# A change to a kernel

A Trainium2 kernel in raw Bass. Each change is traced through the code before it is run; then its result is given, and at the end why.

## The inputs

From the reference program:

~~~python
kernel_name = 'mk_cond_seq_d4_seqx_r8_e497c7'
~~~

The reference program's inputs, by name, type and shape:

~~~text
x: float32 [4, 256, 128]
cond_1024: float32 [4, 128]
mask_BxSxSx11_ik0: int32 [4, 256, 256, 11]
L0_cond_W_mod: float32 [128, 768]
L0_cond_b_mod: float32 [768]
L0_cond_W_qkv: float32 [128, 3072]
L0_cond_W_out: float32 [1024, 128]
L0_cond_b_out: float32 [128]
L0_cond_W1: float32 [128, 512]
L0_cond_b1: float32 [512]
L0_cond_W2: float32 [512, 128]
L0_cond_b2: float32 [128]
L1_cond_W_self: float32 [128, 256]
L1_cond_b_self: float32 [128]
L1_cond_w_bias: float32 [11]
L1_cond_b_bias: float32 []
L1_cond_Wq: float32 [2, 128, 128]
L1_cond_bq: float32 [2, 128]
L1_cond_Wk: float32 [2, 128, 128]
L1_cond_bk: float32 [2, 128]
L1_cond_Wout: float32 [2, 16, 8, 128]
L1_cond_bout: float32 [2, 128]
L2_cond_ln_g: float32 [128]
L2_cond_ln_b: float32 [128]
L2_cond_Wg: float32 [128, 128]
L2_cond_bg: float32 [128]
L2_cond_Wb: float32 [128, 128]
L2_cond_bb: float32 [128]
L2_cond_Wqkv: float32 [384, 128]
L2_cond_bqkv: float32 [384]
L2_cond_Wp: float32 [128, 128]
L2_cond_bp: float32 [128]
L2_cond_W1: float32 [512, 128]
L2_cond_b1: float32 [512]
L2_cond_W2: float32 [128, 512]
L2_cond_b2: float32 [128]
L3_cond_Wqkv: float32 [128, 384]
L3_cond_Wproj: float32 [128, 128]
L3_cond_bproj: float32 [128]
L3_cond_W1: float32 [128, 512]
L3_cond_b1: float32 [512]
L3_cond_W2: float32 [512, 128]
L3_cond_b2: float32 [128]
L3_cond_g1: float32 [128]
L3_cond_be1: float32 [128]
L3_cond_g2: float32 [128]
L3_cond_be2: float32 [128]
L3_cond_Wada: float32 [128, 768]
L3_cond_bada: float32 [768]
~~~

## The kernel

This version passes the check below. Parts that the changes do not touch are left out, as marked.

~~~python
import math
from contextlib import ExitStack
import concourse.bass as bass
from concourse import mybir
ALU = mybir.AluOpType
ACT = mybir.ActivationFunctionType
AX_X = mybir.AxisListType.X
F32 = mybir.dt.float32
BF16 = mybir.dt.bfloat16
I32 = mybir.dt.int32
B, T, D = 4, 256, 128
PB = 2
NT = T // 128
TOK = PB * T
TILES = PB * NT
H = 16
# ... lines 17 to 24 left out
W0_COLS = dict(mod=6 * D, v=H * DH0, out=8 * D, w1=FF, w2=FF)
W1_COLS = dict(self_v=D, self_q=D, q=2 * D, k=2 * D, out=2 * D)
W2_COLS = dict(gamma=D, beta=D, q=D, k=D, v=D)
W3_COLS = dict(q=D, k=D, v=D, w1=FF, w2=FF, ada=6 * D)
VEC_COLS = dict(mods=14, b_out0=1, b2_0=1, b1_0=4, b_self=1, bq1=2, bk1=2, bout1=2,
                ln_g=1, ln_b=1, bq2=1, bk2=1, bp=1, bproj=1, b2_3=1, b1_3=4, g1=1, be1=1, g2=1, be2=1, cond=4)
def columns(widths):
    at, out = 0, {}
    for name, n in widths.items():
        out[name] = (at, at + n)
        at += n
    return out, at
W0_AT, W0_N = columns(W0_COLS)
W1_AT, W1_N = columns(W1_COLS)
W2_AT, W2_N = columns(W2_COLS)
W3_AT, W3_N = columns(W3_COLS)
VEC_AT, VEC_N = columns(VEC_COLS)
(SC0A, SH0A, G0A, GB0A, SC0B, SH0B, G0B, GB0B, SC2, SH2, G2, GB2,
 SC3A, SH3A, G3A, GB3A, SC3B, SH3B, G3B, GB3B) = range(20)
# ... lines 44 to 50 stand in the diff
PT_RING = 3
EXP_LN_SET = "natural_log_exp_and_others"
GELU_SET = "gelu_and_others"
PARTS = 3
SLOTS = PARTS * PARTS
HEADS_PER_O = {0: 2, 2: 4, 3: 4}
EXP_SCALE = {0: float(DH0) ** -0.5, 2: 1.0, 3: float(DH) ** -0.5}
L1_UNITS = 2 * NT
# ... lines 59 to 72 stand in the diff
O_BASE = {a: sum(H // HEADS_PER_O[x[0]] for x in ATTENTIONS[:n]) for n, a in enumerate(ATTENTIONS)}
LN_ORDER = ("0a", "0b", "2a", "2b", "3a", "3b")
X_BEFORE = {"0a": 0, "0b": 1, "2a": 3, "2b": 4, "3a": 5, "3b": 6}
H_AFTER = {"0a": 1, "0b": 2, "2a": 3, "3a": 4, "3b": 5}
X_AFTER = {("project", 0): 1, ("mlp", 0): 2, "layer1": 3, ("project", 2): 4, "2b": 5, ("project", 3): 6, ("mlp", 3): 7}
def schedule():
    order, ticks, ended = [], {}, {}
    step = 0
    def tick(phase):
        order.append(phase)
        ticks[phase] = ticks.get(phase, 0) + 1
        if ticks[phase] == TICKS[phase[0]]:
            ended[phase] = step
    def can_start(phase):
        name = phase[0]
        if name == "gv":
# ... lines 89 to 101 stand in the diff
            phase = next((p for p in LIGHT if p not in ended), None)
            if phase and (phase in ticks or can_start(phase)):
                tick(phase)
        step += 1
    return order
def walk(phases):
    going = {}
    for phase in SCHEDULE:
        if phase not in going:
            name, *args = phase
            going[phase] = phases[name](*args) if name in phases else iter(())
        next(going[phase], None)
def mT_step_of(group):
    return GH * (group + 1) + 1
def mT_step(i):
    return next((g for g in range(GROUPS) if mT_step_of(g) == i), None)
SCHEDULE = schedule()
def s_plan():
    plan = []
    def gv(b):
        for n in range(H // 2):
            plan.append(("G", n, b))
            yield
        for t in range(NT):
            plan.extend([("V by act", t, b), ("V by dve", t, b)])
            yield
    def attention(*a):
        for i in range(STEPS):
            if i < H:
# ... lines 131 to 136 stand in the diff
S_PLAN = s_plan()
S_BANK_OF = {key: n % 2 for n, key in enumerate(S_PLAN)}
def o_at(layer, i):
    v, n = i - O_LAG, HEADS_PER_O[layer]
    return v // n if 0 <= v < H and v % n == n - 1 else None
def work_plan():
    plan = []
    def norm(name, b):
        plan.append(("tok", name, b))
        for _ in range(4):
            yield
        plan.append(("fm", name, b))
        yield
    def project(layer, b):
        plan.append(("proj", layer, b))
        yield
    def mlp(layer, b):
# ... lines 154 to 158 left out
    def layer1(b):
        plan.append(("nz", b))
        yield
        yield
        plan.append(("sf", b))
        yield
        yield
        plan.extend([("q1", b), ("k1", b)])
        yield
        plan.append(("v1", b))
        yield
        yield
        for i in range(L1_UNITS + L1_LAG):
            if 0 <= i - 5 < L1_UNITS:
                plan.append(("y1", i - 5, b))
            if i < L1_UNITS:
                plan.append(("s1", i, b))
            if 0 <= i - 4 < L1_UNITS:
                plan.append(("wT", i - 4, b))
            yield
    def qkv(layer, b):
        plan.extend([("qk", layer, b), ("v", layer, b)])
        yield
    walk(dict(norm=norm, project=project, mlp=mlp, layer1=layer1, qkv=qkv))
    return {key: n for n, key in enumerate(plan)}
WORK = work_plan()
def cond_seq_kernel(nc, x_t, adj, w0, wqk0, w1, w2, w3, wp2, wproj3, vecs, rows, out_t):
    with ExitStack() as ctx:
# ... lines 187 to 205 left out
        sel = sb("sel", [128, GH, 128], BF16)
# ... lines 207 to 248 left out
        nz = sb("nz", [1, PB, T])
# ... lines 250 to 255 left out
        negm = sb("negm", [128, 2, NT, GH])
# ... lines 257 to 261 left out
        aff = sb("aff", [128, L1_UNITS, H, NG])
        amax = sb("amax", [128, L1_UNITS, H])
        asum = sb("asum", [128, L1_UNITS, H])
        arec = sb("arec", [128, L1_UNITS, H])
# ... lines 266 to 281 left out
        def col(at, name, i=0, n=1):
            return vec[:, VEC_AT[name][0] + i:VEC_AT[name][0] + i + n]
        with nc.Block() as block:
# ... lines 285 to 301 left out
            def _(pool):
                done = [0]
                def step(ins):
# ... lines 305 to 309 left out
                step(nc.gpsimd.memset(ident[:], 0.0))
                step(nc.gpsimd.affine_select(out=ident[:], in_=ident[:], compare_op=ALU.not_equal, fill=1.0, base=0,
                                             pattern=[[-1, 128]], channel_multiplier=1))
                nc.gpsimd.tensor_copy(identb[:], ident[:]).then_inc(consts, 1)
                step(nc.gpsimd.memset(sel[:], 0.0))
                for part in range(2):
                    step(nc.gpsimd.affine_select(out=sel[:], in_=sel[:], compare_op=ALU.not_equal, fill=1.0,
                                                 base=-GH * part, pattern=[[-1, GH], [0, 128]], channel_multiplier=1))
                step(nc.gpsimd.memset(mask_qk[:], 0.0))
                step(nc.gpsimd.memset(mask_kq[:], 0.0))
                step(nc.gpsimd.affine_select(out=mask_qk[:], in_=mask_qk[:], compare_op=ALU.is_ge, fill=MASKED, base=0,
                                             pattern=[[-1, 128]], channel_multiplier=1))
                step(nc.gpsimd.affine_select(out=mask_kq[:], in_=mask_kq[:], compare_op=ALU.is_ge, fill=MASKED, base=0,
                                             pattern=[[1, 128]], channel_multiplier=-1))
                step(nc.gpsimd.memset(mask1[:], 1.0))
                step(nc.gpsimd.affine_select(out=mask1[:], in_=mask1[:], compare_op=ALU.is_ge, fill=0.0, base=0,
                                             pattern=[[-DH, H], [0, NG]], channel_multiplier=1))
                step(nc.gpsimd.affine_select(out=mask1[:], in_=mask1[:], compare_op=ALU.is_ge, fill=0.0, base=DH - 1,
                                             pattern=[[DH, H], [0, NG]], channel_multiplier=-1))
                m2v = mask2[:, :, :].rearrange("p c (h g) -> p c h g", g=DH)
                step(nc.gpsimd.memset(mask2[:], 1.0))
                step(nc.gpsimd.affine_select(out=m2v, in_=m2v, compare_op=ALU.is_ge, fill=0.0, base=0,
                                             pattern=[[128, 4], [-32, H], [0, DH]], channel_multiplier=1))
                step(nc.gpsimd.affine_select(out=m2v, in_=m2v, compare_op=ALU.is_ge, fill=0.0, base=31,
# ... lines 334 to 350 left out
            def _(dve):
                done = [0]
                def step(ins):
# ... lines 354 to 358 left out
                step(nc.vector.tensor_scalar(silu[:, 1, :], silu[:, 0, :], 1.0, None, ALU.add))
                step(nc.vector.reciprocal(silu[:, 2, :], silu[:, 1, :]))
# ... lines 361 to 363 left out
                step(nc.vector.tensor_tensor(raw[:, :, :], psum[:, 2, 0:14 * B].rearrange("p (c b) -> p c b", b=B),
# ... lines 365 to 367 left out
                def block_mods(base, sc, sh, gate, bias):
# ... lines 369 to 371 left out
                    step(nc.vector.tensor_scalar(mod(base + 3), raw[:, gate, :], bias, None, ALU.mult))
# ... lines 373 to 376 left out
                for sc, g, be in ((SC3A, "g1", "be1"), (SC3B, "g2", "be2")):
                    step(nc.vector.scalar_tensor_tensor(out=mod(sc + 1), in0=mod(sc), scalar=col(0, be), in1=mod(sc + 1),
                                                        op0=ALU.mult, op1=ALU.add))
                    step(nc.vector.tensor_scalar(mod(sc), mod(sc), col(0, g), None, ALU.mult))
# ... lines 381 to 383 left out
                step(nc.vector.memset(mod(G2), 1.0))
                step(nc.vector.tensor_scalar(mod(GB2), mod(G2), col(0, "bp"), None, ALU.mult))
# ... lines 386 to 455 left out
        pairsum_ready = loop_sem("pairsum_ready")
# ... lines 457 to 462 left out
        nz_ready = by_batch("nz_ready")
# ... lines 464 to 483 left out
        def bank(key):
            return psum[:, W_BANK + slot(key), :]
        def wait_full(eng, key):
            eng.wait_ge(work_full[slot(key)], WORK[key] // 2 + 1)
        read_by = {}
        in_order = list(WORK)
        def wait_free(pe, key):
            if WORK[key] >= 2:
                signal, value = read_by[in_order[WORK[key] - 2]]
# ... lines 493 to 503 left out
        with nc.Fori(0, B // PB) as it:
            with nc.Block() as block:
                @block.sync
                def _(sp):
# ... lines 508 to 522 left out
                                sp.dma_start(scratch[b, p].rearrange("s f t -> f s t"), parts[:, b, p]
                                             ).then_inc(part_in_dram[b][p], 16)
                            for p in range(PARTS):
                                sp.wait_ge(part_in_dram[b][p], 16 * (a + 1))
                                for s in range(2):
                                    by_head = scratch[b, p, s].rearrange("(h d) t -> d h t", d=DH)
                                    for o in range(PARTS):
                                        n = PARTS * p + o if s == 0 else PARTS * o + p
                                        sp.dma_start(stacks[DH * n:DH * n + DH, b, s], by_head
                                                     ).then_inc(stack_ready[b], 16)
                    for b in range(PB):
                        sp.wait_ge(x_ready[b], X_AFTER["mlp", 3])
                        sp.dma_start(out_t[it * PB + b], xT[:, b, :]).then_inc(out_stored, 16)
                    sp.wait_ge(out_stored, 16 * PB)
                @block.gpsimd
                def _(pool):
                    sums = [0]
# ... lines 540 to 545 stand in the diff
                                if u >= 2:
                                    pool.wait_ge(pt_used, u - 1)
                                nc.gpsimd.tensor_tensor(pairsum[:, u % 2, q0:T], pt[:, u % PT_RING, q0:T],
                                                        pt[:, u % PT_RING, T:2 * T - q0], ALU.add
                                                        ).then_inc(pairsum_ready, 1)
                                sums[0] = u + 1
                            yield
                    def norm(name, b):
                        if name != "0b":
                            return
                        pool.wait_ge(pt_used, U_BASE[0, b] + H)
                        for n in range(4):
                            yield
                            pool.wait_ge(pairsum_ready, sums[0])
                            nc.gpsimd.memset(big[64:128, b, n * H * T // 4:(n + 1) * H * T // 4], 0.0
                                             ).then_inc(stack_zero[b], 1)
                            pool.wait_ge(stack_zero[b], n + 1)
                    def layer1(b):
                        for _ in range(7):
                            yield
                        for i in range(L1_UNITS + 4):
                            if i < L1_UNITS:
                                pool.wait_ge(aff_masked[b], i + 1)
                                if i == 0:
                                    pool.wait_ge(cond_step[b], 7)
                                t, d = i // 2, i % 2
                                bias = bias1[:, b, d, t * NG:(t + 1) * NG].unsqueeze(1).broadcast_to([128, H, NG])
                                nc.gpsimd.tensor_tensor(aff[:, i], aff[:, i], bias, ALU.add).then_inc(aff_biased[b], 1)
                            w = i - 1
                            if 0 <= w < L1_UNITS:
                                pool.wait_ge(amax_ready[b], w + 1)
                                pool.wait_ge(aff_biased[b], w + 1)
                                nc.gpsimd.tensor_tensor(aff[:, w], aff[:, w],
                                                        amax[:, w, :].unsqueeze(2).broadcast_to([128, H, NG]),
                                                        ALU.subtract).then_inc(aff_shifted[b], 1)
                            w = i - 3
                            if 0 <= w < L1_UNITS:
                                pool.wait_ge(arec_ready[b], w + 1)
                                if w >= 2:
                                    wait_full(pool, ("wT", w - 2, b))
                                nc.gpsimd.tensor_tensor(wgt[:, w % 2, :, 0:NG], aff[:, w],
                                                        arec[:, w, :].unsqueeze(2).broadcast_to([128, H, NG]),
                                                        ALU.mult).then_inc(wgt_ready[b], 1)
                            yield
                    walk(dict(attention=attention, norm=norm, layer1=layer1))
                @block.scalar
                def _(act):
                    def norm(name, b):
# ... lines 594 to 601 left out
                    def gv(b):
                        act.wait_ge(h_ready[b], 1)
                        nc.scalar.copy(hTb[:, b], hT[:, b]).then_inc(hb_ready[b], 1)
                        for n in range(H // 2):
                            yield
                            act.wait_ge(g_ready[b], n + 1)
                            nc.scalar.copy(gTb[:, b, 2 * n:2 * n + 2], gT[:, b, 2 * n:2 * n + 2]).then_inc(gb_ready[b], 1)
                        for t in range(NT):
                            act.wait_ge(v_full[b], 2 * t + 1)
                            nc.scalar.copy(v0[:, b, t, 0:512], s_bank("V by act", t, b)).then_inc(v_by_act[b], 1)
                            yield
                    def attention(layer, b):
                        width = NT * T if layer != 3 else T + 128
                        for i in range(STEPS):
                            g = mT_step(i)
                            if g is not None:
                                at = G_BASE[layer, b] + g
# ... lines 619 to 624 stand in the diff
                                if u >= PT_RING:
                                    act.wait_ge(pt_used, u - PT_RING + 1)
                                nc.scalar.activation(pt[:, u % PT_RING, 0:width], psum[:, ST_BANK + u % 2, 0:width],
                                                     ACT.Exp, scale=EXP_SCALE[layer]).then_inc(pt_ready, 1)
                            o = o_at(layer, i)
                            if o is not None:
                                o += O_BASE[layer, b]
                                act.wait_ge(pt_used, U_BASE[layer, b] + i - O_LAG + 1)
                                if o >= 2:
                                    act.wait_ge(o_done, o - 1)
                                nc.scalar.activation(rden[:, o % 2, :], psum[:, O_BANK + o % 2, T:2 * T],
                                                     ACT.Ln).then_inc(lnsum_ready, 1)
                                act.wait_ge(lnsum_ready, o + 1)
                                nc.scalar.activation(rden[:, o % 2, :], rden[:, o % 2, :], ACT.Exp, scale=-1.0,
                                                     bias=(lnd if layer == 2 else zero)[:, 0:1]).then_inc(rden_ready, 1)
                            yield
                    def mlp(layer, b):
                        yield
                        nc.scalar.preload_act_table_set(GELU_SET)
                        for c in range(FC):
# ... lines 645 to 647 left out
                            nc.scalar.activation(ff[:, b, c, :], bank(key)[:, (c % 2) * T:(c % 2 + 1) * T], ACT.Gelu,
                                                 bias=col(0, "b1_0" if layer == 0 else "b1_3", c)
                                                 ).then_inc(ff_ready[b], 1)
                            read_by[key] = (ff_ready[b], done)
                        nc.scalar.preload_act_table_set(EXP_LN_SET)
                    def layer1(b):
                        for _ in range(3):
                            yield
                        wait_full(act, ("sf", b))
                        nc.scalar.activation(sfT[:, b], bank(("sf", b))[:, 0:T], ACT.Identity, bias=col(0, "b_self")
                                             ).then_inc(sf_ready[b], 1)
                        read_by["sf", b] = (sf_ready[b], 1)
                        yield
                        yield
                        wait_full(act, ("q1", b))
                        for d in range(2):
                            nc.scalar.activation(q1T[:, b, d], bank(("q1", b))[:, d * T:(d + 1) * T], ACT.Identity,
                                                 bias=bq1s[:, d:d + 1], scale=float(DH) ** -0.5
                                                 ).then_inc(q1_ready[b], 1)
                        read_by["q1", b] = (q1_ready[b], 2)
                        yield
                        yield
                        for i in range(L1_UNITS + 4):
                            w = i - 2
                            if 0 <= w < L1_UNITS:
                                act.wait_ge(aff_shifted[b], w + 1)
                                nc.scalar.activation(aff[:, w], aff[:, w], ACT.Exp).then_inc(aff_exp[b], 1)
                            w = i - 4
                            if 0 <= w < L1_UNITS:
                                key = ("wT", w, b)
                                wait_full(act, key)
                                if w >= 2:
                                    wait_full(act, ("y1", w - 2, b))
                                nc.scalar.copy(wT[:, b, w % 2, :], bank(key)).then_inc(wT_ready[b], 1)
                                read_by[key] = (wT_ready[b], w + 1)
                            yield
                    def qkv(layer, b):
# ... lines 685 to 688 left out
                        for s, name in enumerate("qk"):
                            nc.scalar.activation(parts[:, b, 0, s], bank(key)[:, s * T:(s + 1) * T], ACT.Identity,
# ... lines 691 to 697 left out
                    walk(dict(norm=norm, gv=gv, attention=attention, mlp=mlp, layer1=layer1, qkv=qkv))
                @block.vector
                def _(dve):
# ... lines 701 to 708 left out
                    def gated(key, b, gate, x_updates):
                        wait_full(dve, key)
                        dve.wait_ge(xb_ready[b], xbs[b])
                        nc.vector.scalar_tensor_tensor(out=xT[:, b], in0=bank(key)[:, 0:T], scalar=mod(gate, b),
                                                       in1=xb[:, b], op0=ALU.mult, op1=ALU.add
                                                       ).then_inc(x_ready[b], 1)
                        read_by[key] = (x_ready[b], x_updates)
                    def norm(name, b):
# ... lines 717 to 722 left out
                        for t in range(NT):
                            nc.vector.bn_stats(stats[:, b, t, :], bank(tok)[:, t * 128:(t + 1) * 128]
# ... lines 725 to 732 left out
                        for t in range(NT):
                            nc.vector.tensor_scalar(xn[:, b, t, :], bank(tok)[:, t * 128:(t + 1) * 128],
                                                    mv[:, b, t, 0:1], rstd[:, b, t:t + 1], ALU.subtract, ALU.mult
                                                    ).then_inc(xn_ready[b], 1)
                        read_by[tok] = (xn_ready[b], NT * (n + 1))
# ... lines 738 to 743 left out
                        if name == "2b":
                            dve.wait_ge(xb_ready[b], xbs[b])
                            nc.vector.scalar_tensor_tensor(out=xT[:, b], in0=bank(fm)[:, 0:T], scalar=mod(sc, b),
                                                           in1=xb[:, b], op0=ALU.mult, op1=ALU.add
                                                           ).then_inc(x_ready[b], 1)
                            read_by[fm] = (x_ready[b], X_AFTER["2b"])
                        else:
                            nc.vector.tensor_scalar(hT[:, b], bank(fm)[:, 0:T], mod(sc, b), mod(sc + 1, b),
                                                    ALU.mult, ALU.add).then_inc(h_ready[b], 1)
                            read_by[fm] = (h_ready[b], H_AFTER[name])
                        yield
                    def gv(b):
# ... lines 756 to 764 left out
                    def attention(layer, b):
                        for i in range(STEPS):
                            if i < H:
                                u = U_BASE[layer, b] + i
                                at = G_BASE[layer, b] + i // GH
                                g, j = at % 2, i % GH
                                bk = s_bank("s", u)
                                dve.wait_ge(s_full, u + 1)
                                if layer == 3:
                                    nc.vector.tensor_reduce(negm[:, g, 0, j:j + 1], bk[:, 0:128], AX_X, ALU.max,
                                                            negate=True)
                                    ins = nc.vector.tensor_reduce(negm[:, g, 1, j:j + 1], bk[:, 128:384], AX_X,
                                                                  ALU.max, negate=True)
                                else:
                                    ins = nc.vector.tensor_reduce(negm[:, g, :, j], bk.rearrange("p (q k) -> p q k", q=NT),
                                                                  AX_X, ALU.max, negate=True)
                                ins.then_inc(max_done, 1)
                                if j == GH - 1:
                                    dve.wait_ge(max_done, u + 1)
                                    if at >= 2:
                                        dve.wait_ge(mT_full, at - 1)
                                    hi, lo = m2[:, g, :, 0:GH], m2[:, g, :, GH:2 * GH]
# ... lines 787 to 792 stand in the diff
                                o += O_BASE[layer, b]
                                dve.wait_ge(rden_ready, o + 1)
                                nc.vector.tensor_tensor(oT[:, b, c, :], psum[:, O_BANK + o % 2, 0:T],
                                                        rden[:, o % 2, :], ALU.mult).then_inc(o_done, 1)
                            yield
                    def project(layer, b):
                        yield
                        gated(("proj", layer, b), b, {0: G0A, 2: G2, 3: G3A}[layer], X_AFTER["project", layer])
                    def mlp(layer, b):
# ... lines 802 to 822 stand in the diff
                        dve.wait_ge(cond_step[b], 4)
                        nc.vector.tensor_scalar(keep1[:, b], cond1[:, b], 0.0, None, ALU.is_gt).then_inc(cond_step[b], 1)
                        dve.wait_ge(cond_step[b], 5)
                        nc.vector.tensor_scalar(cond1[:, b], keep1[:, b], 1.0, -NEG, ALU.subtract, ALU.mult
                                                ).then_inc(cond_step[b], 1)
                        dve.wait_ge(cond_step[b], 6)
# ... lines 829 to 834 stand in the diff
                                              sfT[:, b, 0:NG].unsqueeze(1).broadcast_to([128, 4, NG])
                                              ).then_inc(sfrep_ready[b], 1)
                        nc.vector.tensor_scalar(sfb[:, b], sfT[:, b], bout1[:, 0:1], None, ALU.add
                                                ).then_inc(sfrep_ready[b], 1)
                        yield
                        wait_full(dve, ("k1", b))
                        for d in range(2):
                            src = bank(("k1", b))[:, d * NG:(d + 1) * NG].unsqueeze(1)
                            nc.vector.scalar_tensor_tensor(out=kbd[:, b, d].rearrange("p (h m) -> p h m", h=H),
                                                           in0=src.broadcast_to([128, H, NG]), scalar=col(0, "bk1", d),
                                                           in1=mask1[:], op0=ALU.add, op1=ALU.mult
                                                           ).then_inc(kbd_ready[b], 1)
                        read_by["k1", b] = (kbd_ready[b], 2)
                        yield
                        wait_full(dve, ("v1", b))
                        for d in range(2):
                            src = bank(("v1", b))[:, d * D:(d + 1) * D].unsqueeze(1)
                            nc.vector.tensor_tensor(vbd[:, b, d], src.broadcast_to([128, 4, D]), mask2[:], ALU.mult
                                                    ).then_inc(vbd_ready[b], 1)
                        read_by["v1", b] = (vbd_ready[b], 2)
                        yield
                        for i in range(L1_UNITS + L1_LAG):
                            w = i - 5
                            if 0 <= w < L1_UNITS:
# ... lines 859 to 864 left out
                                nc.vector.tensor_tensor(sfb[:, b, t * 128:(t + 1) * 128], bank(key)[:, 0:128],
                                                        sfb[:, b, t * 128:(t + 1) * 128], ALU.add).then_inc(y1_sum[b], 1)
                                read_by[key] = (y1_sum[b], w + 1)
                            if i < L1_UNITS:
# ... lines 869 to 871 left out
                                nc.vector.tensor_tensor(aff[:, i], bank(("s1", i, b))[:, 0:H * NG].rearrange(
                                    "p (h m) -> p h m", h=H), keep, ALU.mult).then_inc(aff_masked[b], 1)
                                read_by["s1", i, b] = (aff_masked[b], i + 1)
                            w = i - 1
                            if 0 <= w < L1_UNITS:
# ... lines 877 to 879 left out
                            if 0 <= w < L1_UNITS:
# ... lines 881 to 885 left out
                        dve.wait_ge(y1_sum[b], L1_UNITS)
                        nc.vector.scalar_tensor_tensor(out=xT[:, b], in0=sfb[:, b], scalar=0.0, in1=xT[:, b],
                                                       op0=ALU.max, op1=ALU.add).then_inc(x_ready[b], 1)
                    def qkv(layer, b):
# ... lines 890 to 894 left out
                        for s, name in enumerate("qk"):
                            nc.vector.scalar_tensor_tensor(out=rest[:, b, s], in0=bank(qk)[:, s * T:(s + 1) * T],
                                                           scalar=col(0, f"b{name}2") if layer == 2 else zero[:, 0:1],
                                                           in1=parts[:, b, 0, s], op0=ALU.add, op1=ALU.subtract
                                                           ).then_inc(rest_ready[b], 1)
                        read_by[qk] = (rest_ready[b], 2 * (a + 1))
                        wait_full(dve, v)
                        for t in range(NT):
                            src = bank(v)[:, t * D:(t + 1) * D].rearrange("p (h d) -> p h d", h=H)
                            if layer == 2:
                                ins = nc.vector.tensor_tensor(vpad[:, b, t, :, 0:DH], src,
                                                              bv2[:, :].rearrange("p (h d) -> p h d", h=H), ALU.add)
                            else:
                                ins = nc.vector.tensor_copy(vpad[:, b, t, :, 0:DH], src)
                            ins.then_inc(vpad_ready[b], 1)
                        read_by[v] = (vpad_ready[b], NT * (a + 1))
                        yield
                        yield
                        dve.wait_ge(part2_ready[b], a + 1)
                        nc.vector.tensor_tensor(parts[:, b, 2], rest[:, b], parts[:, b, 1], ALU.subtract
# ... lines 915 to 921 stand in the diff
                        ins.then_inc(work_full[slot(key)], 1)
                    def norm(name, b):
                        n = LN_ORDER.index(name)
                        if n:
                            pe.wait_ge(x_ready[b], X_BEFORE[name])
                        else:
                            pe.wait_ge(x_loaded[b], 16)
                        key = ("tok", name, b)
                        wait_free(pe, key)
                        for t in range(NT):
                            ins = nc.tensor.transpose(bank(key)[:, t * 128:(t + 1) * 128], xT[:, b, t * 128:(t + 1) * 128],
                                                      ident[:])
                        done(ins, key)
                        for _ in range(4):
                            yield
                        key = ("fm", name, b)
                        wait_free(pe, key)
                        pe.wait_ge(xn_ready[b], NT * (n + 1))
                        for t in range(NT):
                            ins = nc.tensor.transpose(bank(key)[:, t * 128:(t + 1) * 128], xn[:, b, t, :], ident[:])
                        done(ins, key)
                        yield
                    def gv(b):
# ... lines 945 to 959 left out
                    def attention(layer, b):
# ... lines 961 to 990 left out
                        def scores_t(h):
                            u = u_base + h
                            g, j = g_base + h // GH, h % GH
# ... lines 994 to 1029 left out
                            for k in range(NT):
                                lhs = v0[:, b, k, h * DH0:(h + 1) * DH0] if layer == 0 else vpad[:, b, k, h, :]
                                q0 = k * 128 if layer == 3 else 0
                                nc.tensor.matmul(bk[at:at + m, q0:T], lhs, weights[:, k * T:(k + 1) * T - q0],
                                                 start=(k == 0), stop=(k == NT - 1))
                            q0 = 128 if layer == 3 else 0
                            if q0:
                                nc.tensor.matmul(bk[at:at + m, T:T + q0], ones[:, 0:m], weights[:, 0:q0],
                                                 start=True, stop=True)
                            pe.wait_ge(pairsum_ready, u + 1)
                            ins = nc.tensor.matmul(bk[at:at + m, T + q0:2 * T], ones[:, 0:m], pairsum[:, u % 2, q0:T],
                                                   start=True, stop=True)
                            ins.then_inc(pt_used, 1)
                        if layer != 0:
                            pe.wait_ge(stack_ready[b], 16 * 2 * SLOTS * (1 if layer == 2 else 2))
                        for i in range(STEPS):
                            if i < H:
# ... lines 1047 to 1052 stand in the diff
                                values(i - PV_LAG)
                            yield
                    def project(layer, b):
                        chunks = H // HEADS_PER_O[layer]
                        key = ("proj", layer, b)
                        wait_free(pe, key)
                        pe.wait_ge(o_done, O_BASE[layer, b] + chunks)
                        w = (w0s[:, W0_AT["out"][0]:W0_AT["out"][1]].rearrange("p (c n) -> p c n", c=8) if layer == 0
                             else wpad[layer])
                        for c in range(chunks):
                            ins = nc.tensor.matmul(bank(key)[:, 0:T], w[:, c, :], oT[:, b, c, :],
                                                   start=(c == 0), stop=(c == chunks - 1))
                        done(ins, key)
                        yield
                    def mlp(layer, b):
                        ws, at = (w0s, W0_AT) if layer == 0 else (w3s, W3_AT)
                        pe.wait_ge(h_ready[b], H_AFTER["0b" if layer == 0 else "3b"])
                        for n in range(2):
                            key = ("ff", layer, n, b)
                            wait_free(pe, key)
                            for c in range(2):
                                w = at["w1"][0] + (2 * n + c) * 128
                                ins = nc.tensor.matmul(bank(key)[:, c * T:(c + 1) * T], ws[:, w:w + 128], hT[:, b],
# ... lines 1076 to 1081 left out
                        for c in range(FC):
                            pe.wait_ge(ff_ready[b], c + 1 + (FC if layer else 0))
                            ins = nc.tensor.matmul(bank(key)[:, 0:T], ws[:, at["w2"][0] + c * 128:at["w2"][0] + (c + 1) * 128],
# ... lines 1085 to 1087 left out
                    def layer1(b):
# ... lines 1089 to 1091 left out
                        pe.wait_ge(x_ready[b], X_AFTER["mlp", 0])
                        wait_free(pe, ("nz", b))
                        done(nc.tensor.matmul(bank(("nz", b))[0:1, 0:T], ones[:, 0:1], xT[:, b], start=True, stop=True),
                             ("nz", b))
# ... lines 1096 to 1099 left out
                        nc.tensor.matmul(bank(key)[:, 0:T], w1("self_v"), xT[:, b], start=True, stop=False)
                        pe.wait_ge(nz_ready[b], 1)
                        done(nc.tensor.matmul(bank(key)[:, 0:T], qw[:, b, :], nz[:, b], start=False, stop=True), key)
# ... lines 1103 to 1107 left out
                        for d in range(2):
                            ins = nc.tensor.matmul(bank(key)[:, d * T:(d + 1) * T], w1("q", d), sfT[:, b],
# ... lines 1110 to 1113 left out
                        for d in range(2):
                            ins = nc.tensor.matmul(bank(key)[:, d * NG:(d + 1) * NG], w1("k", d), sfT[:, b, 0:NG],
# ... lines 1116 to 1121 left out
                        for d in range(2):
                            ins = nc.tensor.matmul(bank(key)[:, d * D:(d + 1) * D], sfrep[:, b].rearrange("p h m -> p (h m)"),
# ... lines 1124 to 1127 left out
                        for i in range(L1_UNITS + L1_LAG):
                            w = i - 5
                            if 0 <= w < L1_UNITS:
# ... lines 1131 to 1135 left out
                                for c in range(4):
                                    ins = nc.tensor.matmul(bank(key)[:, 0:128], vbd[:, b, d, c, :],
# ... lines 1138 to 1140 left out
                            if i < L1_UNITS:
# ... lines 1142 to 1147 left out
                                done(nc.tensor.matmul(bank(key)[:, 0:H * NG], q1T[:, b, d, t * 128:(t + 1) * 128],
                                                      kbd[:, b, d], start=True, stop=True), key)
                            w = i - 4
                            if 0 <= w < L1_UNITS:
# ... lines 1152 to 1154 left out
                                for c in range(4):
                                    ins = nc.tensor.transpose(bank(key)[:, c * 128:(c + 1) * 128],
# ... lines 1157 to 1160 left out
                    def qkv(layer, b):
# ... lines 1162 to 1165 left out
                        for s, name in enumerate("qk"):
                            ins = nc.tensor.matmul(bank(key)[:, s * T:(s + 1) * T], ws[:, at[name][0]:at[name][1]], hT[:, b],
# ... lines 1168 to 1171 left out
                        for t in range(NT):
                            ins = nc.tensor.matmul(bank(key)[:, t * D:(t + 1) * D], hT[:, b, t * 128:(t + 1) * 128],
# ... lines 1174 to 1176 left out
                    walk(dict(norm=norm, gv=gv, attention=attention, project=project, mlp=mlp, layer1=layer1, qkv=qkv))
# ... lines 1178 to 1226 left out
~~~

## The check

Each version is built for the chip and then run in the instruction-level simulator with its race detector on. The run must end, and the outputs must be finite and agree with the reference within bounds. A version can fail by a data race, a semaphore race, a deadlock, NaN or inf, wrong values, a read of memory that it has not written, or a refusal by the build. The simulator fills memory that was never written with NaN and refuses most reads of bytes that still belong to an earlier tile.

## Change 1, to the kernel above

~~~diff
--- before.py
+++ after.py
@@ -44,7 +44,7 @@
 MODS = 20
 GH = 4
 GROUPS = H // GH
-ST_LAG = GH + 3
+ST_LAG = GH + 2
 PV_LAG = ST_LAG + 2
 O_LAG = PV_LAG + 1
 STEPS = H + O_LAG + 1
@@ -59,14 +59,14 @@
 L1_LAG = 5
 HEAVY = [("gv", 0), ("attention", 0, 0), ("gv", 1), ("attention", 0, 1), ("attention", 2, 0), ("attention", 2, 1),
          ("attention", 3, 0), ("attention", 3, 1)]
-LIGHT = [("norm", "0a", 0), ("norm", "0a", 1)]
+LIGHT = [("norm", "0a", 0), ("norm", "0a", 1), ("edges", 0), ("edges", 1)]
 for _layer, _steps in ((0, (("project", 0), ("norm", "0b"), ("mlp", 0), ("layer1",), ("norm", "2a"), ("qkv", 2))),
                        (2, (("project", 2), ("norm", "2b"), ("norm", "3a"), ("qkv", 3))),
                        (3, (("project", 3), ("norm", "3b"), ("mlp", 3)))):
     LIGHT += [(*p, b) for b in range(PB) for p in _steps]
-TICKS = dict(norm=6, gv=H // 2 + NT + 1, attention=STEPS, project=2, mlp=4, layer1=7 + L1_UNITS + L1_LAG + 1, qkv=5)
-STACK_STEPS = 6
-LIGHT_TICKS = 2
+TICKS = dict(norm=6, edges=8, gv=H // 2 + NT + 1, attention=2 * STEPS, project=2, mlp=4, layer1=7 + L1_UNITS + L1_LAG + 1, qkv=5)
+STACK_TICKS = 16
+LIGHT_TICKS = 1
 ATTENTIONS = [p[1:] for p in HEAVY if p[0] == "attention"]
 U_BASE = {a: H * n for n, a in enumerate(ATTENTIONS)}
 G_BASE = {a: GROUPS * n for n, a in enumerate(ATTENTIONS)}
@@ -89,13 +89,13 @@
             return ("norm", "0a", phase[1]) in ended
         if name == "attention":
             layer, b = phase[1:]
-            return ticks.get(("gv", b), 0) >= 2 if layer == 0 else ended.get(("qkv", layer, b), step) + STACK_STEPS <= step
+            return ticks.get(("gv", b), 0) >= 2 if layer == 0 else ended.get(("qkv", layer, b), step) + STACK_TICKS <= step
         return name != "project" or ("attention", *phase[1:]) in ended
     while len(ended) < len(HEAVY) + len(LIGHT):
         before = None
         for phase in HEAVY:
             if phase not in ended and (phase in ticks or (can_start(phase) and (
-                    before is None or before[0] == "gv" or ticks.get(before, 0) > mT_step_of(GROUPS - 1)))):
+                    before is None or before[0] == "gv" or ticks.get(before, 0) > 2 * mT_step_of(GROUPS - 1)))):
                 tick(phase)
             before = phase
         for _ in range(LIGHT_TICKS):
@@ -131,6 +131,7 @@
                 plan.append(("s", U_BASE[a] + i))
             if mT_step(i) is not None:
                 plan.append(("mT", G_BASE[a] + mT_step(i)))
+            yield
             yield
     walk(dict(gv=gv, attention=attention))
     return plan
@@ -540,6 +541,7 @@
                     def attention(layer, b):
                         q0 = 128 if layer == 3 else 0
                         for i in range(STEPS):
+                            yield
                             if 0 <= i - ST_LAG < H:
                                 u = U_BASE[layer, b] + i - ST_LAG
                                 pool.wait_ge(pt_ready, u + 1)
@@ -619,6 +621,7 @@
                                 act.wait_ge(mT_full, at + 1)
                                 nc.scalar.copy(mT[:, at % 2, :], s_bank("mT", at)[:, 0:T // 2].bitcast(BF16)
                                                ).then_inc(mT_ready, 1)
+                            yield
                             if 0 <= i - ST_LAG < H:
                                 u = U_BASE[layer, b] + i - ST_LAG
                                 act.wait_ge(st_full, u + 1)
@@ -787,6 +790,7 @@
                                     nc.vector.tensor_copy(hi, negm[:, g]).then_inc(negm_hi, 1)
                                     dve.wait_ge(negm_hi, at + 1)
                                     nc.vector.tensor_tensor(lo, negm[:, g], hi, ALU.subtract).then_inc(m2_ready, 1)
+                            yield
                             o = o_at(layer, i)
                             if o is not None:
                                 c = o
@@ -802,21 +806,18 @@
                         for _ in range(3):
                             yield
                         gated(("y", layer, b), b, {0: G0B, 3: G3B}[layer], X_AFTER["mlp", layer])
-                    def layer1(b):
+                    def edges(b):
                         adj_m = [adj_s[:, b, d].rearrange("p i (m l) -> p (i m) l", l=NL) for d in range(2)]
                         wb = wbias[:, 0:NL].unsqueeze(1).broadcast_to([128, NT * NG, NL])
                         dve.wait_ge(adj_loaded[b], 16 * 2 * NT)
                         for d in range(2):
+                            yield
                             nc.vector.tensor_tensor(adj_w[:, b, d], adj_m[d], wb, ALU.mult).then_inc(adjw_ready[b], 1)
-                        yield
-                        wait_full(dve, ("nz", b))
-                        nc.vector.tensor_scalar(nz[:, b], bank(("nz", b))[0:1, 0:T], 0.0, None, ALU.not_equal
-                                                ).then_inc(nz_ready[b], 1)
-                        read_by["nz", b] = (nz_ready[b], 1)
                         for d in range(2):
+                            yield
                             nc.vector.tensor_reduce(cond1[:, b, d], adj_m[d], AX_X, ALU.add).then_inc(cond_step[b], 1)
-                        yield
                         for d in range(2):
+                            yield
                             dve.wait_ge(adjw_ready[b], d + 1)
                             nc.vector.tensor_reduce(vb1[:, b, d], adj_w[:, b, d], AX_X, ALU.add).then_inc(cond_step[b], 1)
                         yield
@@ -829,6 +830,15 @@
                         nc.vector.scalar_tensor_tensor(out=bias1[:, b], in0=vb1[:, b], scalar=wbias[:, NL:NL + 1],
                                                        in1=cond1[:, b], op0=ALU.add, op1=ALU.add
                                                        ).then_inc(cond_step[b], 1)
+                        yield
+                    def layer1(b):
+                        yield
+                        wait_full(dve, ("nz", b))
+                        nc.vector.tensor_scalar(nz[:, b], bank(("nz", b))[0:1, 0:T], 0.0, None, ALU.not_equal
+                                                ).then_inc(nz_ready[b], 1)
+                        read_by["nz", b] = (nz_ready[b], 1)
+                        yield
+                        yield
                         yield
                         dve.wait_ge(sf_ready[b], 1)
                         nc.vector.tensor_copy(sfrep[:, b, :, 0:NG],
@@ -915,7 +925,8 @@
                                                 ).then_inc(part3_ready[b], 1)
                     nc.vector.tensor_copy(mods[:], mods_all[:, :, bass.ds(it * PB, PB)]).then_inc(mods_ready, 1)
                     nc.vector.tensor_copy(qw[:], qw_all[:, bass.ds(it * PB, PB), :]).then_inc(mods_ready, 1)
-                    walk(dict(norm=norm, gv=gv, attention=attention, project=project, mlp=mlp, layer1=layer1, qkv=qkv))
+                    walk(dict(norm=norm, gv=gv, attention=attention, project=project, mlp=mlp, edges=edges,
+                              layer1=layer1, qkv=qkv))
                 @block.tensor
                 def _(pe):
                     def done(ins, key):
@@ -1047,6 +1058,7 @@
                                 scores(i)
                             if mT_step(i) is not None:
                                 shift_rows(mT_step(i))
+                            yield
                             if 0 <= i - ST_LAG < H:
                                 scores_t(i - ST_LAG)
                             if 0 <= i - PV_LAG < H:
~~~

### Trace

1. Hunks in order.
- `ST_LAG` 7→6; by derivation `PV_LAG` 8, `O_LAG` 9, `STEPS` 26.
- `LIGHT` gains two `edges` phases. `TICKS` gains `edges=8` and `attention=2 * STEPS` (52). `STACK_TICKS` is 16, `LIGHT_TICKS` 1.
- `can_start` uses the new name; the overlap threshold becomes `2 * mT_step_of(GROUPS - 1)` = 34.
- `s_plan` attention: a second yield per step (S banks).
- Pool, ACT, DVE and PE attention: one more yield per step, at the top in Pool, mid-step in the others.
- DVE `layer1` loses the adj_w/cond1/vb1/keep1/bias1 work to `edges`, which is added to DVE's `walk`; nz stays.

2. Does each attention generator yield 52 times, and does each tick hold matching halves? Pool: `yield`, body, `yield`: 2×26. ACT: the mT copy, `yield`, exp and o work, `yield`. DVE: max and m2, `yield`, o, `yield`. PE: scores and shift_rows, `yield`, scores_t and values, `yield`. The 52nd `next` stops at the last yield after the second half of step 25, and no code follows it. `s_plan` appends "s" and "mT" and then yields twice, so both keys fall in the first half, exactly where PE calls `scores(i)` and `shift_rows`. The order of S_PLAN therefore equals PE's order of issue, which is what bank alternation rests on.

3. Is mT ready with the shorter lag? `mT_step_of` gives 5, 9, 13, 17. scores_t(h) is at step h+6. Group 0: the transpose and ACT's copy are in the first half of step 5; scores_t(0) is in the second half of step 6. Group 1: 9 against scores_t(4) at 10. Group 3: 17 against scores_t(12) at 18. The producing tick is always earlier, so a PE wait on mT_ready cannot block its own producer.

4. Is mT overwritten while in use? `mT[:, at % 2, :]` for group 2 is copied at step 13 after `act.wait_ge(mT_full, at + 1)`. Its old content, group 0, was last used by scores_t(3) at step 9. PE issued that before the step-13 transpose that raises mT_full, and the Trainium skill's TensorE page says matmuls start and complete in program order. The slot is free when mT_full arrives.

5. The pt ring, u = i−6. ACT's exp at step i waits `pt_used` ≥ u−2, which is values(u−3), at step u+5 = i−1: earlier. Pool at step i waits `pt_used` ≥ u−1, values(u−2), at step u+6 = i, second half; that one needs pairsum_ready u−1, from Pool two steps before. No circle. First trip: u=0 has no ring wait. Middle: u=8 at step 14, exp waits for values(5), step 13. Last: u=15 at step 21, values(15) at step 23, o at step 24, inside 26. The PV−ST and O−PV gaps are as they were.

6. The rden and O side. `o_at` for layer 0 completes chunk o at v=2o+1, step 2o+10; ACT waits `pt_used`, from PE at step 2o+9. DVE's oT product is in the same second half, after ACT's rden_ready. Chunk o+2 starts at v=2o+4, step 2o+12, after the DVE read of step 2o+10. PE's own bank wait is among lines left out; the tick order gives it nothing later to wait for.

7. Could two attentions overlap so that u goes out of order? The next starts once the previous has ticked more than 34, so 35: the first half of step 17 is done, including the last mT. In that same schedule step the new one does scores(0), after the old since HEAVY lists it first. New scores_t(0) at step 6 coincides with old step 23; old scores_t(15) was step 21. New values(0) at step 8 is old step 25; old values(15) was 23, and old o was 24. For attention (0,1), `gv` 1 must reach two ticks first, so the new one starts at old tick 36: an odd offset. New scores_t(0), tick index 13, meets old index 48, step 24 first half; new values(0), index 17, comes after old has ended. Still ordered, so counters based on U_BASE stay monotonic.

8. Does `gv` keep ahead? attention(0,b) starts at gv tick 2, when ACT has run its gTb copy n=0. Heads are consumed one per two ticks and gTb pairs are made one per tick. v0 is done by about gv tick 11, and values(0) is attention tick 18. More slack than before.

9. Does the schedule terminate? `LIGHT` runs in sequence; norm 0a for both batches is first, which both gv need. edges has no start condition. qkv(2,b) ends, and 16 steps later attention(2,b) may start; with no qkv ended, `step + 16 <= step` is false. project waits on attention ended, that is 52 ticks, which TICKS gives. All phases end.

10. edges by hand on DVE. Yields: two before adj_w, two before cond1, two before vb1, one before the cond chain, one at the end: eight, equal to `edges=8`. Tick 1 waits adj_loaded; ticks 2 and 3 write adj_w; 4 and 5 cond1; 6 and 7 vb1 after `wait_ge(adjw_ready[b], d + 1)`; tick 8 the chain. cond_step counts 2+2=4, then 5, 6, 7, each awaited before the dependent operation. Unlisted engines get `iter(())` and `next(..., None)`.

11. Do the consumers still see this data? Pool reads bias1 after `pool.wait_ge(cond_step[b], 7)`. DVE's own `wait_ge(cond_step[b], 5)` covers keep1, which it later uses as a mask. edges(b) precedes layer1(b) in LIGHT, so neither can wait on later work.

12. layer1's tick alignment: the DVE yields before sfrep were four (after adj_w, nz/cond1, vb1, chain); now one before nz, then three. sfrep follows the fourth yield again, and later ticks keep step with work_plan. nz still waits `wait_full` and sets `read_by["nz", b]`. WORK has no edges keys, and LIGHT order among work keys is unchanged, so work-bank slots keep their parity.

13. Could early `dve.wait_ge(adj_loaded[b], 16 * 2 * NT)` block? The four loads are issued in sync lines left out, as are any aliases of adj_w or cond1 with other storage. The printed stack DMAs wait on parts, and nothing printed puts adj loads behind them. wbias is a loop-invariant weight whose load is not shown either.

14. Pool's norm "0b" still waits `pt_used` ≥ U_BASE[0,b]+16 and its own `sums[0]`; project(0,b) and hence attention(0,b) ended earlier. No new wait ahead of its producer.

15. Weighing: no race, deadlock or miscount follows from printed lines. The riskiest new access is bias1, cond1 and adj_w written early, during layer-0 attention; `pool.wait_ge(cond_step[b], 7)` closes the read side, and adj_loaded closes the input. What remains is the unseen loading order and storage sharing. The forecast is that the version passes.

Verdict before the run: it passes the check (chance of passing: 85 in 100).

### Result

The version passed the check.

## Why change 1 passed

A near version failed with a data race:

~~~text
RaceCondition: Serialization hazard (Pool instruction with Q7 core 4 writing SBUF partitions 64-79 then Pool instruction with Q7 core 0 writing SBUF partitions 64-79): the earlier instruction is Pool instruction #80 and engine Pool is only synchronized with Pool instructions through #78 when the current instruction issues; two Q7 cores both reading, or both writing, the same 16 SBUF partitions at the same time can corrupt data and hang the Pool engine (seen on trn2 hardware). Make the Pool engine wait for the earlier instruction's completion before it issues the current one.
Earlier instruction:
[cut]
~~~

From that version to this one (the hunks that bear on the fault; 8 others are left out):

~~~diff
--- before.py
+++ after.py
@@ -45,5 +45,5 @@
 GH = 4
 GROUPS = H // GH
-ST_LAG = GH + 3
+ST_LAG = GH + 2
 PV_LAG = ST_LAG + 2
 O_LAG = PV_LAG + 1
@@ -60,11 +60,11 @@
 HEAVY = [("gv", 0), ("attention", 0, 0), ("gv", 1), ("attention", 0, 1), ("attention", 2, 0), ("attention", 2, 1),
          ("attention", 3, 0), ("attention", 3, 1)]
-LIGHT = [("norm", "0a", 0), ("norm", "0a", 1)]
+LIGHT = [("norm", "0a", 0), ("norm", "0a", 1), ("edges", 0), ("edges", 1)]
 for _layer, _steps in ((0, (("project", 0), ("norm", "0b"), ("mlp", 0), ("layer1",), ("norm", "2a"), ("qkv", 2))),
                        (2, (("project", 2), ("norm", "2b"), ("norm", "3a"), ("qkv", 3))),
                        (3, (("project", 3), ("norm", "3b"), ("mlp", 3)))):
     LIGHT += [(*p, b) for b in range(PB) for p in _steps]
-TICKS = dict(norm=6, gv=H // 2 + NT + 1, attention=STEPS, project=2, mlp=4, layer1=7 + L1_UNITS + L1_LAG + 1, qkv=5)
-STACK_STEPS = 6
+TICKS = dict(norm=6, edges=8, gv=H // 2 + NT + 1, attention=2 * STEPS, project=2, mlp=4, layer1=7 + L1_UNITS + L1_LAG + 1, qkv=5)
+STACK_TICKS = 16
 LIGHT_TICKS = 1
 ATTENTIONS = [p[1:] for p in HEAVY if p[0] == "attention"]
@@ -96,5 +96,5 @@
         for phase in HEAVY:
             if phase not in ended and (phase in ticks or (can_start(phase) and (
-                    before is None or before[0] == "gv" or ticks.get(before, 0) > mT_step_of(GROUPS - 1)))):
+                    before is None or before[0] == "gv" or ticks.get(before, 0) > 2 * mT_step_of(GROUPS - 1)))):
                 tick(phase)
             before = phase
@@ -541,4 +542,5 @@
                         q0 = 128 if layer == 3 else 0
                         for i in range(STEPS):
+                            yield
                             if 0 <= i - ST_LAG < H:
                                 u = U_BASE[layer, b] + i - ST_LAG
~~~

The rule comes from the message: two Pool instructions in which different Q7 cores write the same 16 partitions need a wait between them.

The fragile place is Pool's `norm`, where `nc.gpsimd.memset(big[64:128, ...` starts at partition 64. Its guard is `pool.wait_ge(pairsum_ready, sums[0])`, which covers only instructions up to the latest pairsum.

Near version, recounted: attention(0,1) runs schedule steps 25–51 with its last pairsum at 47. layer1(0) runs 45–61, its last two `wgt` products at 57 and 58. norm 0b(1) starts at 75, and no pairsum follows 47 before it. `wait_full(pool, ("wT", w - 2, b))` at w=3 covers the w=1 product (PE's wait for that product is among the lines left out), leaving exactly two unsynchronised. That matches "through #78" and #80, so #80 is likely the w=3 product, core 4, against the memset's core 0.

Passing version: `attention=2 * STEPS` with Pool's added `yield` stretches attention(0,1) over 42–93; pairsums run 55–85. layer1(0)'s last product is at 83, so the pairsum at 85 follows it and `sums[0]` = 32 covers it before the memsets, which begin at 101. In the original kernel, `LIGHT_TICKS = 2` gave the same order: last product at 42, last pairsum at 44.

The trace in hindsight. The forecast was right. The recounts in steps 3 to 7 and 10 hold.

The deciding place was only brushed: step 14 checked that the waits of norm "0b" have earlier producers, not whether `sums[0]` also covers layer1's Pool products. No step placed layer1(0) against the pairsums of attention(0,1), so the real risk was not closed; the riskiest access named in step 15, `bias1`, was not it.

Step 6 (PE's bank wait), step 11 (keep1 as mask) and step 13 (adjacency loads, storage sharing) leaned on left-out lines. The result settles those doubts for the simulator; for a chip they are not run.

To carry over. When a change re-times interleaved phases, list the last Pool instructions before each Pool access with a different start partition, and check by schedule step that an explicit Pool drain stands between, or that the semaphore it waits on is raised, directly or through another engine's wait, by the last of them or by a Pool compute instruction after them.
